# A change to a kernel

A Trainium2 kernel in Tile for eight cores. Each change is traced through the code before it is run; then its result is given, and at the end why.

## The inputs

From the reference program:

~~~python
kernel_name = 'mk_seq_preln_d1_jaxref_r4_ae2892'
~~~

The reference program's inputs, by name, type and shape, before any split over the cores:

~~~text
L0_attn_x: bfloat16 [16, 1024, 256]
L0_attn_W_omega: bfloat16 [256, 256]
L0_attn_b_omega: bfloat16 [256]
L0_attn_log_scale: bfloat16 [256]
L0_attn_ln_gamma: bfloat16 [1024]
L0_attn_ln_beta: bfloat16 [1024]
L0_attn_W1: bfloat16 [512, 1024]
L0_attn_b1: bfloat16 [512]
L0_attn_W2: bfloat16 [256, 512]
L0_attn_b2: bfloat16 [256]
L0_ffn_W1: bfloat16 [1024, 256]
L0_ffn_b1: bfloat16 [1024]
L0_ffn_W2: bfloat16 [256, 1024]
L0_ffn_b2: bfloat16 [256]
~~~

## The kernel

This version passes the check below. Parts that the changes do not touch are left out, as marked.

~~~python
import numpy as np
import ml_dtypes
import concourse.bass as bass
import concourse.tile as tile
from concourse import mybir
from concourse.libnrt import (
    PhysicalAddress,
    get_dma_mask_from_physical,
    logical_to_physical_core_id,
)
BF = mybir.dt.bfloat16
F32 = mybir.dt.float32
# ... lines 13 to 16 left out
PSUM = bass.MemoryType.PSUM
S = 1024
D = 256
EPS = 1e-5
TURN = 65536.0
SIN_SCALE = float(np.float32(2 * np.pi / TURN * (1 - 4e-7)))
CORES = 8
GROUPS = [
# ... lines 25 to 41 left out
def kernel(tc, ins, outs):
# ... lines 43 to 52 left out
    tok_np = np.concatenate(
        [tok[t0 : t0 + n].reshape(128, n // 128, 6) for _, t0, n in GROUPS], axis=1
    ).astype(np.float32)
    col0 = np.cumsum([0] + [n // 128 for _, _, n in GROUPS]).tolist()
    rows_d = nc.inline_tensor(rows_np, name="rows_c")
    tok_d = nc.inline_tensor(tok_np, name="tok_c")
    id_d = nc.inline_tensor(np.eye(128, dtype=ml_dtypes.bfloat16), name="ident_c")
    from contextlib import ExitStack
    with ExitStack() as st:
        cp = st.enter_context(tc.tile_pool(name="consts", bufs=1))
        wn = st.enter_context(tc.tile_pool(name="wnat", bufs=1))
        sp = st.enter_context(tc.tile_pool(name="work", bufs=2))
        sm = st.enter_context(tc.tile_pool(name="small", bufs=3))
        po = st.enter_context(tc.tile_pool(name="outp", bufs=1))
        pmm = st.enter_context(tc.tile_pool(name="pmm", bufs=3, space=PSUM))
        ptr = st.enter_context(tc.tile_pool(name="ptr", bufs=1, space=PSUM))
        ptk = st.enter_context(tc.tile_pool(name="ptk", bufs=2, space=PSUM))
        pom = st.enter_context(tc.tile_pool(name="pom", bufs=2, space=PSUM))
        xt = {}
        def load_x(gi, eng):
            b, t0, n = GROUPS[gi]
            k = n // 128
            t = cp.tile([128, k, D], BF, name=f"x{gi}")
            eng.dma_start(
# ... lines 77 to 101 stand in the diff
        nc.sync.dma_start(
            out=f_n[:, 1, :].rearrange("p (h k) -> p h k", h=2),
            in_=ins["L0_ffn_W2"].rearrange("(h p) k -> p h k", p=128)[
# ... lines 105 to 117 stand in the diff
                out=w1_n[:, q, :], in_=ins["L0_attn_W1"][:, bass.ds(hq * 512, 512)]
            )
            nc.sync.dma_start(
                out=vrow[4 * q : 4 * q + 4, :],
                in_=ins["L0_attn_ln_gamma"].rearrange("(k p) -> k p", p=128)[bass.ds(hq * 4, 4), :],
            )
        g.dma_start(
            out=vrow[8:12, :], in_=ins["L0_attn_ln_beta"].rearrange("(k p) -> k p", p=128)
        )
# ... lines 127 to 144 stand in the diff
            load_x(gi, nc.sync)
        ones_b = cp.tile([128, 1], BF, name="ones_b")
        v.memset(ones_b[:], 1.0)
        ones_f = cp.tile([128, 128], F32, name="ones_f")
# ... lines 149 to 162 stand in the diff
                pe.transpose(t[:, off : off + n], src, ident[:n, :n])
            dst_evac(t[:, :width])
        g.memset(pay[:, 514:516], 0.0)
        dummy = wn.tile([128, 2], F32, name="dummy")
        def prep_vec():
            s.activation(dummy[:, 0:1], halfpi[:], ACT.Exp)
            s.activation(els[:], ls_c[:], ACT.Exp)
            v.tensor_scalar(
                out=els[:], in0=els[:], scalar1=float(TURN / (2 * np.pi)), scalar2=None,
                op0=ALU.mult,
            )
            v.tensor_tensor(out=bvec[:], in0=els[:], in1=bo_c[:], op=ALU.mult)
        def prep_btab(a, b):
            for h in range(2):
                g.tensor_scalar(
                    out=btab[:, h, a:b], in0=btab[:, 1, a:b], scalar1=bvec[:, h : h + 1],
                    scalar2=0.0, op0=ALU.mult, op1=ALU.add,
                )
        def prep_wo():
            wo_s = wn.tile([128, 2, 256], BF, name="wo_s")
            for h in range(2):
                v.tensor_scalar(
                    out=wo_s[:, h, :], in0=wo_n[:, h, :], scalar1=els[:, h : h + 1],
                    scalar2=None, op0=ALU.mult,
                )
            woT = cp.tile([128, 2, 256], BF, name="woT")
            transpose_blocks(
                lambda p: s.copy(out=woT[:].rearrange("p a b -> p (a b)"), in_=p),
                [
                    (kd * 256 + e * 128, 128, wo_s[:, e, kd * 128 : (kd + 1) * 128])
                    for kd in range(2)
                    for e in range(2)
                ],
                512,
            )
            w["woT"] = woT
        vec = cp.tile([128, 20], F32, name="vec")
        vecb = cp.tile([128, 20], BF, name="vecb")
        w1T = wn.tile([128, 1024], BF, name="w1T")
        ps1 = {}
        def prep_w1_tr():
            t = pmm.tile([128, 1024], BF, name="tr", tag="mm")
# ... lines 205 to 217 stand in the diff
            v.tensor_scalar(
                out=gm[:], in0=vec[:, 0:8], scalar1=1.0 / 1024, scalar2=None, op0=ALU.mult
            )
            t = pmm.tile([128, 512], F32, name="mps", tag="mm")
            for k in range(8):
                pe.matmul(
                    t[:, :128], gm[:, k : k + 1].to_broadcast([128, 128]),
                    w1T[:, k * 128 : (k + 1) * 128], start=k == 0, stop=k == 7,
                )
            u = pmm.tile([128, 512], F32, name="cps", tag="mm")
            for k in range(4):
                pe.matmul(
                    u[:, 0:1], w1T[:, k * 128 : (k + 1) * 128], vecb[:, 8 + k : 9 + k],
                    start=k == 0, stop=k == 3,
                )
            ps1["mean"], ps1["c"] = t, u
        def prep_w1():
            for k in range(4):
                v.scalar_tensor_tensor(
                    out=pay[:, k * 128 : (k + 1) * 128], in0=w1T[:, k * 128 : (k + 1) * 128],
                    scalar=vec[:, k : k + 1], in1=ps1["mean"][:, :128],
                    op0=ALU.mult, op1=ALU.subtract,
                )
            c = wn.tile([128, 1], F32, name="chalf")
            v.scalar_tensor_tensor(
                out=c[:], in0=b1_c[:], scalar=0.5, in1=ps1["c"][:, 0:1],
                op0=ALU.mult, op1=ALU.add,
            )
            v.tensor_copy(out=pay[:, 512:513], in_=c[:])
            v.tensor_tensor(
                out=pay[:, 513:514], in0=c[:], in1=pay[:, 512:513], op=ALU.subtract
            )
        asum = wn.tile([128, 2], F32, name="asum")
        part = wn.tile([1, 2], F32, name="part")
        parts = wn.tile([1, CORES, 2], F32, name="parts")
        fq = wn.tile([128, 2, 256], BF, name="fq")
        def prep_abs():
            for q in range(2):
                v.tensor_reduce(
                    out=asum[:, q : q + 1], in_=f_n[:, q, :], axis=mybir.AxisListType.X,
                    op=ALU.add, apply_absolute_value=True,
                )
            t = ptr.tile([128, 16], F32, name="aps", tag="tr")
            pe.matmul(t[0:1, 0:2], ones_f[:, 0:1], asum[:], start=True, stop=True)
            v.tensor_copy(out=part[:], in_=t[0:1, 0:2])
            inc = cc.remote_dma_broadcast_einops(
                parts[:], part[:], remote_sem=cc.sems[NG + 1], repeat="R p f -> S p R f"
            )
            cc.wait_inc(cc.sems[NG + 1], inc, acquire=[parts[:]])
        def prep_quant():
            aps_ = pmm.tile([128, 512], F32, name="aps2", tag="mm")
            aps = aps_[:, :16]
            pe.matmul(
                aps, ones_f[0:1, :], parts[:].rearrange("p r f -> p (r f)"),
                start=True, stop=True,
            )
            tot = wn.tile([128, 2], F32, name="tot")
            v.tensor_reduce(
                out=tot[:], in_=aps.rearrange("p (r f) -> p f r", f=2),
                axis=mybir.AxisListType.X, op=ALU.add,
            )
            th = wn.tile([128, 4], F32, name="th")
            c = 0.5 / float(1024 * 256)
            for q, sg in enumerate((1.0, -1.0)):
                v.tensor_scalar(
                    out=th[:, 2 * q : 2 * q + 2], in0=tot[:], scalar1=sg * c,
                    scalar2=sg * 0.5 * EPS, op0=ALU.mult, op1=ALU.add,
                )
            lo = wn.tile([128, 2, 256], BF, name="qlo")
            hi = wn.tile([128, 2, 256], BF, name="qhi")
            for q in range(2):
                v.tensor_scalar(
                    out=hi[:, q, :], in0=f_n[:, q, :], scalar1=th[:, q : q + 1], scalar2=None,
                    op0=ALU.is_gt,
                )
                v.tensor_scalar(
                    out=lo[:, q, :], in0=f_n[:, q, :], scalar1=th[:, 2 + q : 3 + q],
                    scalar2=None, op0=ALU.is_lt,
                )
# ... lines 297 to 312 stand in the diff
            for q in range(2):
                v.tensor_tensor(
                    out=ca[:, q, :], in0=cv[:, q, :, 512], in1=cv[:, q, :, 513], op=ALU.add
                )
            c1 = cp.tile([128, 4], F32, name="c1")
            v.tensor_tensor(out=c1[:], in0=ca[:, 0, :], in1=ca[:, 1, :], op=ALU.add)
            w["c1"] = c1
            w["fb1"] = vec[:, 12:20]
        G = {gi: {} for gi in range(len(GROUPS))}
        NG = len(GROUPS)
        LAST = NG - 1
# ... lines 324 to 329 stand in the diff
            bst = sm.tile([128, 4, 6], F32, name="bst", tag="bst")
            mv = sm.tile([128, 4, 2], F32, name="mv", tag="mv")
            for i in range(k):
# ... lines 333 to 350 stand in the diff
                    out=xp[:, i, :], in0=xg[:, i, :], scalar1=q["nmean"][:, i : i + 1],
# ... lines 352 to 365 stand in the diff
            xres = sp.tile([128, 4, D], BF, name="xres", tag="xres", bufs=3)
            for i in range(k):
                g.tensor_scalar(
                    out=xres[:, i, :], in0=xg[:, i, :], scalar1=q["r1"][:, i : i + 1],
                    scalar2=q["nb2"][:, i : i + 1], op0=ALU.mult, op1=ALU.add,
                )
                g.tensor_tensor(out=xres[:, i, :], in0=xres[:, i, :], in1=b2r[:], op=ALU.add)
            q["xres"] = xres
        def a_tr(gi):
            t0, N, k, i0 = dims(gi)
            xp = G[gi]["xp"]
            xpT = sp.tile([128, 2, 512], BF, name="xpT", tag="xpT")
            tp = ptr.tile([128, 2, 512], BF, name="tp", tag="tr")
            for i in range(k):
                for h in range(2):
                    pe.transpose(
                        tp[:, h, i * 128 : (i + 1) * 128], xp[:, i, h * 128 : (h + 1) * 128], ident[:]
                    )
            s.copy(
                out=xpT[:, :, :N].rearrange("f h (p i) -> f h i p", i=k),
                in_=tp[:, :, :N].rearrange("f h (i p) -> f h i p", i=k),
            )
            G[gi]["xpT"] = xpT
        def a_om(gi, h):
            t0, N, k, i0 = dims(gi)
            xpT = G[gi]["xpT"]
            if h == 0:
                G[gi]["phi"] = sp.tile([128, 2, 512], I32, name="phi", tag="phi")
            phi = G[gi]["phi"]
            if True:
                om = pom.tile([128, 512], F32, name="om", tag="om")
                for kd in range(2):
                    pe.matmul(
# ... lines 399 to 404 stand in the diff
                    init = G[gi - 1]["phi"][:, h, pN - 1 : pN]
# ... lines 406 to 427 stand in the diff
            G[gi]["Y"] = sp.tile([128, 2, 2, 512], BF, name="Y", tag="Y")
            G[gi]["Y2"] = sp.tile([128, 2, 2, 512], BF, name="Y2", tag="Y2", bufs=1)
        def a_y(gi, j):
            t0, N, k, i0 = dims(gi)
            cm, Y = G[gi]["cm"], G[gi]["Y"]
            for h in range(2):
                init = 0.0
                if t0:
                    pN = GROUPS[gi - 1][2]
                    init = G[gi - 1]["Y"][:, j, h, pN - 1 : pN]
                v.tensor_tensor_scan(
                    Y[:, j, h, :N], ratio[:, t0 : t0 + N], cm[:, j, h, :N], init, ALU.mult, ALU.add
                )
        def a_y2(gi, j):
            t0, N, k, i0 = dims(gi)
            s.activation(G[gi]["Y2"][:, j, :, :N], G[gi]["Y"][:, j, :, :N], ACT.Square)
        def a_ret(gi):
            t0, N, k, i0 = dims(gi)
            Y, cs = G[gi]["Y"], G[gi]["cs"]
            m1 = sp.tile([128, 2, 2, 512], BF, name="m1", tag="m1", bufs=1)
            m2 = sp.tile([128, 2, 2, 512], BF, name="m2", tag="m2", bufs=1)
            R = sp.tile([128, 2, 2, 512], BF, name="R", tag="R")
            f = lambda t: t.rearrange("p a b n -> p (a b) n")
# ... lines 451 to 457 stand in the diff
                )
            v.tensor_tensor(out=R[:, 1, :, :N], in0=m2[:, 0, :, :N], in1=m2[:, 1, :, :N], op=ALU.subtract)
            G[gi]["R"] = R
        def a_stat(gi):
            t0, N, k, i0 = dims(gi)
            q = G[gi]
            cm, R, Y2 = q["cm"], q["R"], q["Y2"]
            ss = ptr.tile([128, 4, 4], F32, name="ss", tag="tr")
            for c, src in ((0, cm), (1, R), (2, Y2)):
                for i in range(k):
                    sl = slice(i, N, k)
                    for u in range(4):
                        pe.matmul(
# ... lines 471 to 476 stand in the diff
            v.tensor_tensor(out=sb[:, :k, 5], in0=sb[:, :k, 2], in1=q["v1"], op=ALU.add)
            v.tensor_tensor(out=sb[:, :k, 4], in0=sb[:, :k, 3], in1=sb[:, :k, 3], op=ALU.mult)
            v.tensor_tensor(out=sb[:, :k, 5], in0=sb[:, :k, 5], in1=sb[:, :k, 4], op=ALU.subtract)
            g.tensor_tensor(out=sb[:, :k, 6], in0=sb[:, :k, 5], in1=mhalf[:, :k], op=ALU.pow)
            AB = sm.tile([128, 4, 2], BF, name="AB", tag="AB")
            for j in range(2):
                g.tensor_tensor(
                    out=AB[:, :k, j], in0=sb[:, :k, 6], in1=tokc[:, i0 : i0 + k, 3 + j], op=ALU.mult
                )
            q["AB"] = AB
        def a_rows(gi):
            t0, N, k, i0 = dims(gi)
            AB = G[gi]["AB"]
            rows = sp.tile([128, 2, 512], BF, name="rows", tag="rows", bufs=1)
            for j in range(2):
                rp_ = pmm.tile([128, 512], F32, name="rowp", tag="mm")
                for i in range(k):
                    pe.matmul(
                        rp_[:, i * 128 : (i + 1) * 128],
                        AB[:, i, j : j + 1].to_broadcast([128, 128]), ident[:],
                        start=True, stop=True,
                    )
                s.copy(
                    out=rows[:, j, :N].rearrange("f (p i) -> f i p", i=k),
                    in_=rp_[:, :N].rearrange("f (i p) -> f i p", i=k),
                )
            G[gi]["rows"] = rows
        def a_cx(gi):
            t0, N, k, i0 = dims(gi)
            q = G[gi]
            rows = q["rows"]
            cx = sp.tile([128, 8, 512], BF, name="cx", tag="cx", bufs=2)
            for j, src in enumerate((q["cm"], q["R"])):
                v.tensor_tensor(
                    out=cx[:, 4 * j : 4 * j + 4, :N],
                    in0=src[:].rearrange("p a b n -> p (a b) n")[:, :, :N],
                    in1=rows[:, j : j + 1, :N].to_broadcast([128, 4, N]), op=ALU.mult,
                )
            q["cx"] = cx
        def m_w1(gi, m):
            t0, N, k, i0 = dims(gi)
            cx = G[gi]["cx"]
            if m == 0:
                G[gi]["h1"] = sp.tile([128, 4, 512], BF, name="h1", tag="h1", bufs=1)
            h1 = G[gi]["h1"]
            z = pmm.tile([128, 512], F32, name="z", tag="mm")
            for kk in range(8):
                pe.matmul(
                    z[:, :N], wcat[:, 2 * m + kk // 4, (kk % 4) * 128 :][:, :128], cx[:, kk, :N],
                    start=kk == 0, stop=kk == 7,
                )
            s.activation(h1[:, m, :N], z[:, :N], ACT.Gelu, bias=w["c1"][:, m : m + 1])
        def m_w2(gi):
            t0, N, k, i0 = dims(gi)
# ... lines 531 to 534 left out
            mv = sm.tile([128, 4, 2], F32, name="mv2", tag="mv2")
# ... lines 536 to 553 left out
            sc = sm.tile([128, 3, 4], F32, name="sc2", tag="sc2")
            ve, rstd, nmean = (sc[:, j, :k] for j in range(3))
# ... lines 556 to 559 left out
        def m_xn(gi):
            t0, N, k, i0 = dims(gi)
            q = G[gi]
            xn = sp.tile([128, 4, D], BF, name="xn", tag="xn", bufs=1)
            for i in range(k):
                (v if gi == LAST else g).tensor_scalar(
                    out=xn[:, i, :], in0=q["x1"][:, i, :], scalar1=q["nmean2"][:, i : i + 1],
                    scalar2=q["rstd2"][:, i : i + 1], op0=ALU.add, op1=ALU.mult,
                )
            q["xn"] = xn
        def m_x1b(gi):
            t0, N, k, i0 = dims(gi)
            q = G[gi]
            x1b = sp.tile([128, 4, D], BF, name="x1b", tag="x1b")
            for i in range(k):
                g.tensor_tensor(out=x1b[:, i, :], in0=q["x1"][:, i, :], in1=fb2r[:], op=ALU.add)
            q["x1b"] = x1b
        def m_tr(gi):
            t0, N, k, i0 = dims(gi)
            xn = G[gi]["xn"]
            xnT = sp.tile([128, 2, 512], BF, name="xnT", tag="xnT")
            tp = ptr.tile([128, 2, 512], BF, name="tp2", tag="tr")
            for i in range(k):
                for h in range(2):
                    pe.transpose(
                        tp[:, h, i * 128 : (i + 1) * 128], xn[:, i, h * 128 : (h + 1) * 128], ident[:]
                    )
            s.copy(out=xnT[:, :, :N], in_=tp[:, :, :N])
            G[gi]["xnT"] = xnT
        def m_f1(gi, part):
            t0, N, k, i0 = dims(gi)
            xnT = G[gi]["xnT"]
            if "hf" not in G[gi]:
                G[gi]["hf"] = sp.tile([128, 8, 512], BF, name="hf", tag="hf", bufs=1)
                G[gi]["o"] = po.tile([128, k, D], BF, name=f"o{gi}")
            hf = G[gi]["hf"]
            for m in part:
# ... lines 597 to 603 stand in the diff
        def m_f2(gi, part):
            t0, N, k, i0 = dims(gi)
            q = G[gi]
            hf, o, x1b = q["hf"], q["o"], q["x1b"]
            a, b = part * k // 2, (part + 1) * k // 2
            if a == b:
                return
            z = ptk.tile([128, 2, 256], F32, name="zo", tag="tk")
# ... lines 612 to 618 stand in the diff
        recv = [
            nc.dram_tensor(f"rv{gi}", [CORES - 1, n, D], BF)
            for gi, (_, _, n) in enumerate(GROUPS)
# ... lines 622 to 629 stand in the diff
                    lg = arm.logical
                    base = lg - lg % CORES
                    node = arm.node_id_4 & 1
                    root = logical_to_physical_core_id(base, node, trn_type="TRN2")
                    yield arm, base, lg % CORES, node, root
            def send(gi):
                o = G[gi]["o"]
                b, t0, N = GROUPS[gi]
                nc.sync.dma_start(
                    out=out[b, t0 : t0 + N, :].rearrange("(p i) d -> p i d", p=128), in_=o[:]
                )
                for arm, base, r, node, root in arms():
                    if r:
                        pa = PhysicalAddress.from_phys(root, node_id=arm.node_id_4)
                        cc.remote_dma(
                            recv[gi][r - 1].rearrange("(p i) d -> p i d", p=128), o[:], remote_sem=cc.sems[gi],
                            pid=pa.pnc, routing_id=pa.rid,
                            dma_engine_mask=get_dma_mask_from_physical(arm.pa.phys, root),
                        )
            def collect(gi):
                b, t0, N = GROUPS[gi]
                for arm, base, r, node, root in arms():
                    if r == 0:
                        total = 0
                        for q in range(1, CORES):
                            src = logical_to_physical_core_id(base + q, node, trn_type="TRN2")
                            total += bin(get_dma_mask_from_physical(src, root)).count("1")
# ... lines 657 to 689 stand in the diff
                        m_f1(i - 1, (0, 1))
                    if F:
                        m_w2(i)
                        m_xn(i)
                    if M:
                        m_f1(i - 1, (2, 3, 4, 5, 6, 7))
                        m_f2(i - 1, 0)
                        m_f2(i - 1, 1)
                    if F:
                        m_x1b(i)
                    if has(i - 2):
                        collect(i - 2)
# ... lines 702 to 785 stand in the diff
                period(i)
            collect(NG - 1)
~~~

## The check

Each version is built for the chip and then run in the instruction-level simulator with its race detector on. The run must end, and the outputs must be finite and agree with the reference within bounds. A version can fail by a data race, a semaphore race, a deadlock, NaN or inf, wrong values, a read of memory that it has not written, or a refusal by the build. The simulator fills memory that was never written with NaN and refuses most reads of bytes that still belong to an earlier tile. Tile gives a tile its slot at its first write; tiles of one tag take their slots in the order in which the code first writes them, while other ready work may be reordered; a deadlock over slots is found when the kernel is built.

## Change 1, to the kernel above

~~~diff
--- before.py
+++ after.py
@@ -77,25 +77,31 @@
                 out=t[:], in_=x[b, t0 : t0 + n, :].rearrange("(p i) d -> p i d", p=128)
             )
             xt[gi] = t
-        pid = nc.sync.partition_id()
-        load_x(0, nc.sync)
-        wo_n = wn.tile([128, 2, 256], BF, name="wo_n")
-        s.dma_start(
-            out=wo_n[:], in_=ins["L0_attn_W_omega"].rearrange("(h p) d -> p h d", p=128)
-        )
-        def colvec(name, k, eng):
-            t = wn.tile([128, k], BF, name=f"cv_{name}")
-            eng.dma_start(out=t[:], in_=ins[name].rearrange("(k p) -> p k", p=128))
-            return t
-        ls_c = colvec("L0_attn_log_scale", 2, s)
-        bo_c = colvec("L0_attn_b_omega", 2, s)
         ident = cp.tile([128, 128], BF, name="ident")
-        nc.sync.dma_start(out=ident[:], in_=id_d[:, :])
         ratio = cp.tile([128, S], F32, name="ratio")
         btab = cp.tile([128, 2, S], F32, name="btab")
         tokc = cp.tile([128, 16, 6], F32, name="tokc")
         vrow = wn.tile([20, 128], BF, name="vrow")
         f_n = wn.tile([128, 2, 256], BF, name="f_n")
+        wo_n = wn.tile([128, 2, 256], BF, name="wo_n")
+        w1_n = wn.tile([128, 2, 512], BF, name="w1_n")
+        w2_n = wn.tile([32, 512], BF, name="w2_n")
+        b1_c = wn.tile([128, 1], BF, name="b1_c")
+        def colvec(name, k, eng):
+            t = wn.tile([128, k], BF, name=f"cv_{name}")
+            eng.dma_start(out=t[:], in_=ins[name].rearrange("(k p) -> p k", p=128))
+            return t
+        load_x(0, nc.sync)
+        nc.sync.dma_start(out=tokc[:], in_=tok_d[:, :, :])
+        s.dma_start(out=wo_n[:], in_=ins["L0_attn_W_omega"].rearrange("(h p) d -> p h d", p=128))
+        ls_c = colvec("L0_attn_log_scale", 2, s)
+        bo_c = colvec("L0_attn_b_omega", 2, s)
+        nc.sync.dma_start(out=ident[:], in_=id_d[:, :])
+        nc.sync.dma_start(
+            out=btab[:, 1, :256], in_=rows_d[1:2, :256].partition_broadcast(128)
+        )
+        pid = nc.sync.partition_id()
+        half = pid % 2
         nc.sync.dma_start(
             out=f_n[:, 0, :], in_=ins["L0_ffn_W1"][bass.ds(pid * 128, 128), :]
         )
@@ -105,13 +111,6 @@
                 :, :, bass.ds(pid * 128, 128)
             ],
         )
-        nc.sync.dma_start(out=tokc[:], in_=tok_d[:, :, :])
-        load_x(1, nc.sync)
-        nc.sync.dma_start(
-            out=btab[:, 1, :256], in_=rows_d[1:2, :256].partition_broadcast(128)
-        )
-        half = pid % 2
-        w1_n = wn.tile([128, 2, 512], BF, name="w1_n")
         for q in range(2):
             hq = half if q == 0 else 1 - half
             nc.sync.dma_start(
@@ -127,18 +126,17 @@
         g.dma_start(
             out=vrow[12:20, :], in_=ins["L0_ffn_b1"].rearrange("(k p) -> k p", p=128)
         )
-        b1_c = wn.tile([128, 1], BF, name="b1_c")
         g.dma_start(out=b1_c[:], in_=ins["L0_attn_b1"].rearrange("(p o) -> p o", o=1))
-        w2_n = wn.tile([32, 512], BF, name="w2_n")
+        load_x(1, nc.sync)
         nc.sync.dma_start(out=w2_n[:], in_=ins["L0_attn_W2"][:, :])
         nc.sync.dma_start(out=ratio[:, :256], in_=rows_d[0:1, :256].partition_broadcast(128))
         nc.sync.dma_start(
             out=btab[:, 1, 256:], in_=rows_d[1:2, 256:].partition_broadcast(128)
         )
-        nc.sync.dma_start(out=ratio[:, 256:], in_=rows_d[0:1, 256:].partition_broadcast(128))
         load_x(2, nc.sync)
         b2r = cp.tile([128, 256], BF, name="b2r")
         nc.sync.dma_start(out=b2r[:], in_=ins["L0_attn_b2"][:].partition_broadcast(128))
+        nc.sync.dma_start(out=ratio[:, 256:], in_=rows_d[0:1, 256:].partition_broadcast(128))
         fb2r = cp.tile([128, 256], BF, name="fb2r")
         nc.sync.dma_start(out=fb2r[:], in_=ins["L0_ffn_b2"][:].partition_broadcast(128))
         for gi in range(3, len(GROUPS)):
@@ -149,14 +147,16 @@
         v.memset(ones_f[:], 1.0)
         halfpi = cp.tile([128, 1], F32, name="halfpi")
         v.memset(halfpi[:], float(np.pi / 2))
-        mhalf = cp.tile([128, 8], F32, name="mhalf")
+        mhalf = cp.tile([128, 16], F32, name="mhalf")
         v.memset(mhalf[:], -0.5)
         w = {}
         els = cp.tile([128, 2], F32, name="els")
         bvec = cp.tile([128, 2], F32, name="bvec")
-        FW, F1O, F2O, W2O = 1156, 516, 772, 1028
-        pay = cp.tile([128, FW], BF, name="pay")
-        wcat = cp.tile([128, CORES, FW], BF, name="wcat")
+        W2O, AW, F1O, F2O, BW = 516, 644, 0, 256, 512
+        pay = cp.tile([128, AW], BF, name="pay")
+        payb = cp.tile([128, BW], BF, name="payb")
+        wcat = cp.tile([128, CORES, AW], BF, name="wcat")
+        fcat = cp.tile([128, CORES, BW], BF, name="fcat")
         def transpose_blocks(dst_evac, blocks, width):
             t = pmm.tile([128, 1024], BF, name="tr", tag="mm")
             for off, n, src in blocks:
@@ -205,13 +205,17 @@
             pe.transpose(t[:, :20], vrow[:], ident[:20, :20])
             v.tensor_copy(out=vec[:], in_=t[:, :20])
             v.tensor_copy(out=vecb[:], in_=t[:, :20])
+        def prep_w1_half(q, e):
             transpose_blocks(
-                lambda p: s.copy(out=w1T[:], in_=p),
-                [
-                    (k * 128, 128, w1_n[:, k // 4, (k % 4) * 128 :][:, :128])
-                    for k in range(8)
-                ],
-                1024,
+                lambda p: e(out=w1T[:, q * 512 : (q + 1) * 512], in_=p),
+                [(k * 128, 128, w1_n[:, q, k * 128 : (k + 1) * 128]) for k in range(4)],
+                512,
+            )
+        def prep_w2_tr():
+            transpose_blocks(
+                lambda p: s.copy(out=pay[:, W2O:], in_=p),
+                [(k * 32, 32, w2_n[:, k * 128 : (k + 1) * 128]) for k in range(4)],
+                128,
             )
         def prep_w1_mean():
             gm = wn.tile([128, 8], BF, name="gm")
@@ -297,16 +301,22 @@
             v.tensor_tensor(out=fq[:], in0=hi[:], in1=lo[:], op=ALU.subtract)
         def prep_f_tr():
             transpose_blocks(
-                lambda p: s.copy(out=pay[:, F1O:], in_=p),
-                [(q * 128, 128, fq[:, q // 2, (q % 2) * 128 :][:, :128]) for q in range(4)]
-                + [(512 + k * 32, 32, w2_n[:, k * 128 : (k + 1) * 128]) for k in range(4)],
-                FW - F1O,
-            )
-        def gather_weights():
+                lambda p: s.copy(out=payb[:], in_=p),
+                [(q * 128, 128, fq[:, q // 2, (q % 2) * 128 :][:, :128]) for q in range(4)],
+                512,
+            )
+        def gather(dst, src, sem):
             inc = cc.remote_dma_broadcast_einops(
-                wcat[:], pay[:], remote_sem=cc.sems[NG], repeat="R p f -> S p R f"
-            )
-            cc.wait_inc(cc.sems[NG], inc, acquire=[wcat[:]])
+                dst[:], src[:], remote_sem=sem, repeat="R p f -> S p R f"
+            )
+            cc.wait_inc(sem, inc, acquire=[dst[:]])
+        def warm(n):
+            t = ptk.tile([128, 512], F32, name="warm", tag="tk")
+            for _ in range(n):
+                pe.matmul(
+                    t[:], w["woT"][:, 0, :128], w["woT"][:].rearrange("p a b -> p (a b)"),
+                    start=True, stop=True,
+                )
         def prep_bias():
             ca = wn.tile([128, 2, 4], F32, name="ca")
             cv = wcat[:].rearrange("p (m two) f -> p two m f", two=2)
@@ -324,6 +334,13 @@
         def dims(gi):
             b, t0, N = GROUPS[gi]
             return t0, N, N // 128, col0[gi]
+        lnt = cp.tile([128, 8, 16], F32, name="lnt")
+        junk = wn.tile([128, 2, D], BF, name="junk")
+        sums = cp.tile([128, 2, 16], F32, name="sums")
+        def ln_views(gi):
+            t0, N, k, i0 = dims(gi)
+            names = ("ve", "rstd", "rp", "nmean", "r1", "nb2", "v1", "var")
+            G[gi].update({n: lnt[:, j, i0 : i0 + k] for j, n in enumerate(names)})
         def a_ln(gi):
             t0, N, k, i0 = dims(gi)
             xg = xt[gi]
@@ -333,18 +350,55 @@
                 v.bn_stats(out=bst[:, i, :], in_=xg[:, i, :])
             for i in range(k):
                 v.bn_aggr(out=mv[:, i, :], in_=bst[:, i, :])
-            sc = sm.tile([128, 8, 4], F32, name="sc", tag="sc")
-            ve, rstd, rp, nmean, r1, nb2, v1, t1 = (sc[:, j, :k] for j in range(8))
-            mean, var = mv[:, :k, 0], mv[:, :k, 1]
+            ln_views(gi)
+            q = G[gi]
+            q["var"] = mv[:, :k, 1]
+            g.tensor_scalar(out=q["ve"], in0=q["var"], scalar1=1.0, scalar2=EPS, op0=ALU.mult, op1=ALU.add)
+            g.tensor_tensor(out=q["rstd"], in0=q["ve"], in1=mhalf[:, :k], op=ALU.pow)
+            v.tensor_scalar(out=q["nmean"], in0=mv[:, :k, 0], scalar1=-1.0, scalar2=None, op0=ALU.mult)
+        def ln_cols(i0, i1, e):
+            ve, rstd, rp, nmean, r1, nb2, v1, var = (lnt[:, j, i0:i1] for j in range(8))
+            e.tensor_tensor(out=rp, in0=rstd, in1=tokc[:, i0:i1, 4], op=ALU.mult)
+        def ln_rest(gi0, gi1):
+            i0, i1 = col0[gi0], col0[gi1]
+            ve, rstd, rp, nmean, r1, nb2, v1, var = (lnt[:, j, i0:i1] for j in range(8))
+            if gi1 - gi0 == 1:
+                var = G[gi0]["var"]
+            g.tensor_scalar(out=r1, in0=rstd, scalar1=1.0, scalar2=1.0, op0=ALU.mult, op1=ALU.add)
+            g.tensor_tensor(out=nb2, in0=nmean, in1=rstd, op=ALU.mult)
+            g.tensor_tensor(out=v1, in0=rstd, in1=rstd, op=ALU.mult)
+            g.tensor_tensor(out=v1, in0=v1, in1=var, op=ALU.mult)
+            g.tensor_scalar(out=v1, in0=v1, scalar1=0.25, scalar2=EPS, op0=ALU.mult, op1=ALU.add)
+        def ln_sums(gi, i):
+            c = col0[gi] + i
+            s.activation(junk[:, 0, :], xt[gi][:, i, :], ACT.Copy, accum_out=sums[:, 0, c : c + 1])
+            s.activation(junk[:, 1, :], xt[gi][:, i, :], ACT.Square, accum_out=sums[:, 1, c : c + 1])
+        def ln_batch(gi0, gi1):
+            i0, i1 = col0[gi0], col0[gi1]
+            for gi in range(gi0, gi1):
+                ln_views(gi)
+            ve, rstd, rp, nmean, r1, nb2, v1, var = (lnt[:, j, i0:i1] for j in range(8))
+            g.tensor_scalar(
+                out=nmean, in0=sums[:, 0, i0:i1], scalar1=-1.0 / D, scalar2=0.0,
+                op0=ALU.mult, op1=ALU.add,
+            )
+            g.tensor_tensor(out=r1, in0=nmean, in1=nmean, op=ALU.mult)
+            g.tensor_scalar(
+                out=ve, in0=sums[:, 1, i0:i1], scalar1=1.0 / D, scalar2=0.0,
+                op0=ALU.mult, op1=ALU.add,
+            )
+            g.tensor_tensor(out=var, in0=ve, in1=r1, op=ALU.subtract)
+            g.tensor_scalar(out=var, in0=var, scalar1=0.0, scalar2=0.0, op0=ALU.max, op1=ALU.add)
             g.tensor_scalar(out=ve, in0=var, scalar1=1.0, scalar2=EPS, op0=ALU.mult, op1=ALU.add)
-            g.tensor_tensor(out=rstd, in0=ve, in1=mhalf[:, :k], op=ALU.pow)
-            v.tensor_scalar(out=nmean, in0=mean, scalar1=-1.0, scalar2=None, op0=ALU.mult)
-            G[gi].update(r1=r1, nb2=nb2, v1=v1, t1=t1, rstd=rstd, rp=rp, nmean=nmean, var=var)
+            g.tensor_tensor(out=rstd, in0=ve, in1=mhalf[:, : i1 - i0], op=ALU.pow)
+            ln_cols(i0, i1, g)
+            ln_rest(gi0, gi1)
         def a_xp(gi):
             t0, N, k, i0 = dims(gi)
             xg, q = xt[gi], G[gi]
             e = v if gi < 1 else g
-            e.tensor_tensor(out=q["rp"], in0=q["rstd"], in1=tokc[:, i0 : i0 + k, 4], op=ALU.mult)
+            if gi < 3:
+                ln_cols(i0, i0 + k, e)
             xp = sp.tile([128, 4, D], BF, name="xp", tag="xp", bufs=2)
             for i in range(k):
                 e.tensor_scalar(
@@ -352,14 +406,6 @@
                     scalar2=q["rp"][:, i : i + 1], op0=ALU.add, op1=ALU.mult,
                 )
             q["xp"] = xp
-            r1, nb2, v1, t1, rstd, nmean, var = (
-                q[n] for n in ("r1", "nb2", "v1", "t1", "rstd", "nmean", "var")
-            )
-            g.tensor_scalar(out=r1, in0=rstd, scalar1=1.0, scalar2=1.0, op0=ALU.mult, op1=ALU.add)
-            g.tensor_tensor(out=nb2, in0=nmean, in1=rstd, op=ALU.mult)
-            g.tensor_tensor(out=t1, in0=rstd, in1=rstd, op=ALU.mult)
-            g.tensor_tensor(out=t1, in0=t1, in1=var, op=ALU.mult)
-            g.tensor_scalar(out=v1, in0=t1, scalar1=0.25, scalar2=EPS, op0=ALU.mult, op1=ALU.add)
         def a_xres(gi):
             t0, N, k, i0 = dims(gi)
             xg, q = xt[gi], G[gi]
@@ -399,6 +445,12 @@
                         om[:, :N], w["woT"][:, kd, h * 128 : (h + 1) * 128], xpT[:, kd, :N],
                         start=kd == 0, stop=kd == 1,
                     )
+                G[gi]["om", h] = om
+        def a_scan(gi):
+            t0, N, k, i0 = dims(gi)
+            phi = G[gi]["phi"]
+            for h in range(2):
+                om = G[gi]["om", h]
                 init = 0.0
                 if t0:
                     pN = GROUPS[gi - 1][2]
@@ -406,22 +458,25 @@
                 v.tensor_tensor_scan(
                     phi[:, h, :N], btab[:, h, t0 : t0 + N], om[:, :N], init, ALU.add, ALU.add
                 )
-        def a_sin(gi):
+        def a_ab(gi):
             t0, N, k, i0 = dims(gi)
             phi = G[gi]["phi"]
             low = phi[:].bitcast(I16).rearrange("p h (n two) -> p h n two", two=2)[:, :, :N, 0]
-            cs = sp.tile([128, 2, 2, 512], BF, name="cs", tag="cs")
             ab = sp.tile([128, 2, 512], F32, name="ab", tag="ab", bufs=1)
             s.activation(ab[:, :, :N], low, ACT.Abs)
-            s.activation(cs[:, 0, :, :N], ab[:, :, :N], ACT.Sin, scale=-SIN_SCALE, bias=halfpi[:])
-            s.activation(cs[:, 1, :, :N], low, ACT.Sin, scale=SIN_SCALE)
+            G[gi].update(ab=ab, low=low)
+        def a_cs(gi):
+            t0, N, k, i0 = dims(gi)
+            cs = sp.tile([128, 2, 2, 512], BF, name="cs", tag="cs")
+            s.activation(cs[:, 0, :, :N], G[gi]["ab"][:, :, :N], ACT.Sin, scale=-SIN_SCALE, bias=halfpi[:])
+            s.activation(cs[:, 1, :, :N], G[gi]["low"], ACT.Sin, scale=SIN_SCALE)
             G[gi]["cs"] = cs
         def a_cm(gi):
             t0, N, k, i0 = dims(gi)
             cs, xpT = G[gi]["cs"], G[gi]["xpT"]
             cm = sp.tile([128, 2, 2, 512], BF, name="cm", tag="cm")
             for j in range(2):
-                v.tensor_tensor(
+                (g if j and gi != LAST else v).tensor_tensor(
                     out=cm[:, j, :, :N], in0=cs[:, j, :, :N], in1=xpT[:, :, :N], op=ALU.mult
                 )
             G[gi]["cm"] = cm
@@ -451,7 +506,7 @@
             v.tensor_tensor(
                 out=f(m1[:])[:, :, :N], in0=f(Y[:])[:, :, :N], in1=f(cs[:])[:, :, :N], op=ALU.mult
             )
-            v.tensor_tensor(out=R[:, 0, :, :N], in0=m1[:, 0, :, :N], in1=m1[:, 1, :, :N], op=ALU.add)
+            g.tensor_tensor(out=R[:, 0, :, :N], in0=m1[:, 0, :, :N], in1=m1[:, 1, :, :N], op=ALU.add)
             for j in range(2):
                 v.tensor_tensor(
                     out=m2[:, j, :, :N], in0=Y[:, 1 - j, :, :N], in1=cs[:, j, :, :N], op=ALU.mult
@@ -471,6 +526,11 @@
                             ss[:, i, c : c + 1], src[:, u // 2, u % 2, sl], ones_b[:],
                             start=u == 0, stop=u == 3,
                         )
+            q["ss"] = ss
+        def a_var(gi):
+            t0, N, k, i0 = dims(gi)
+            q = G[gi]
+            ss = q["ss"]
             sb = sm.tile([128, 4, 8], F32, name="sb", tag="sb")
             v.tensor_tensor(out=sb[:, :k, 0:3], in0=ss[:, :k, 0:3], in1=tokc[:, i0 : i0 + k, 0:3], op=ALU.mult)
             v.tensor_tensor(out=sb[:, :k, 3], in0=sb[:, :k, 0], in1=sb[:, :k, 1], op=ALU.add)
@@ -597,7 +657,7 @@
                 z = pmm.tile([128, 512], F32, name="zf", tag="mm")
                 for kd in range(2):
                     pe.matmul(
-                        z[:, :N], wcat[:, m, F1O + kd * 128 : F1O + (kd + 1) * 128], xnT[:, kd, :N],
+                        z[:, :N], fcat[:, m, F1O + kd * 128 : F1O + (kd + 1) * 128], xnT[:, kd, :N],
                         start=kd == 0, stop=kd == 1,
                     )
                 s.activation(hf[:, m, :N], z[:, :N], ACT.Relu, bias=w["fb1"][:, m : m + 1])
@@ -612,7 +672,7 @@
             for i in range(a, b):
                 for kk in range(8):
                     pe.matmul(
-                        z[:, i - a, :], hf[:, kk, i * 128 : (i + 1) * 128], wcat[:, kk, F2O:W2O],
+                        z[:, i - a, :], hf[:, kk, i * 128 : (i + 1) * 128], fcat[:, kk, F2O:BW],
                         start=kk == 0, stop=kk == 7,
                     )
             v.tensor_tensor(out=o[:, a:b, :], in0=z[:, : b - a, :], in1=x1b[:, a:b, :], op=ALU.add)
@@ -622,8 +682,8 @@
         ]
         with tc.collective(
             replica_groups=[list(range(CORES))],
-            shared_outs=[wcat[:], parts[:]] + [r[:, :, :] for r in recv],
-            sems=len(GROUPS) + 2,
+            shared_outs=[wcat[:], fcat[:], parts[:]] + [r[:, :, :] for r in recv],
+            sems=len(GROUPS) + 3,
         ) as cc, tc.manual_schedule():
             def arms():
                 for arm in tc.SwitchCoreId([mybir.EngineType.Pool], n=512):
@@ -657,33 +717,23 @@
                         cc.wait_entry_barrier(synchronizes=[recv[gi][:, :, :]])
                         cc.wait_inc(cc.sems[gi], total, acquire=[recv[gi][:, :, :]])
                 with tc.If(pid == 0):
-                    nc.sync.dma_start(
-                        out=out[2 + b :: 2, t0 : t0 + N, :].rearrange("q n d -> q (n d)"),
-                        in_=recv[gi][:, :, :].rearrange("q n d -> q (n d)"),
-                    )
+                    for c in range(0, N, 128):
+                        nc.sync.dma_start(
+                            out=out[2 + b :: 2, t0 + c : t0 + c + 128, :].rearrange("q n d -> q (n d)"),
+                            in_=recv[gi][:, c : c + 128, :].rearrange("q n d -> q (n d)"),
+                        )
             def has(i):
                 return 0 <= i < NG
             def period(i, skip=False):
                 F, M = has(i), has(i - 1)
                 P1, P2, P3 = (has(i + j) for j in (1, 2, 3))
-                if P1 and not skip:
-                    a_cm(i + 1)
-                    a_y(i + 1, 0)
-                if F:
-                    m_w1(i, 0)
-                if M:
-                    m_tr(i - 1)
-                if P1 and not skip:
-                    a_y(i + 1, 1)
-                if F:
-                    m_w1(i, 1)
-                if P2:
-                    a_tr(i + 2)
-                if P1:
-                    a_xres(i + 1)
-                    a_ret(i + 1)
                 if not P1:
                     if F:
+                        m_w1(i, 0)
+                    if M:
+                        m_tr(i - 1)
+                    if F:
+                        m_w1(i, 1)
                         m_w1(i, 2)
                         m_w1(i, 3)
                     if M:
@@ -702,84 +752,114 @@
                     if M:
                         send(i - 1)
                     return
+                if not skip:
+                    a_cm(i + 1)
+                m_w1(i, 0)
+                if P2:
+                    a_tr(i + 2)
                 if M:
-                    m_f1(i - 1, (0, 1))
-                if F:
-                    m_w1(i, 2)
+                    m_xn(i - 1)
+                a_y(i + 1, 0)
+                m_w1(i, 1)
+                a_y(i + 1, 1)
                 if P2:
                     a_om(i + 2, 0)
                     a_om(i + 2, 1)
+                if M:
+                    m_tr(i - 1)
                 a_y2(i + 1, 0)
+                a_ret(i + 1)
+                m_w1(i, 2)
+                a_y2(i + 1, 1)
+                if M:
+                    m_f1(i - 1, (0, 1))
+                if P2:
+                    a_scan(i + 2)
+                a_stat(i + 1)
+                if M:
+                    m_x1b(i - 1)
+                a_var(i + 1)
+                m_w1(i, 3)
+                if P2:
+                    a_ab(i + 2)
                 if M:
                     m_f1(i - 1, (2, 3))
-                a_y2(i + 1, 1)
-                if F:
-                    m_w1(i, 3)
-                if P3:
-                    a_ln(i + 3)
+                a_xres(i + 1)
+                a_rows(i + 1)
+                a_cx(i + 1)
                 if M:
-                    m_f1(i - 1, (4, 5))
-                a_stat(i + 1)
+                    m_f1(i - 1, (4, 5, 6, 7))
+                m_w2(i)
+                if P2:
+                    a_cs(i + 2)
                 if P3:
                     a_xp(i + 3)
                 if M:
-                    m_f1(i - 1, (6, 7))
-                if P2:
-                    a_sin(i + 2)
-                if F:
-                    m_w2(i)
-                a_rows(i + 1)
-                if M:
                     m_f2(i - 1, 0)
-                if F:
-                    m_xn(i)
-                a_cx(i + 1)
-                if F:
-                    m_x1b(i)
                 if has(i - 2):
                     collect(i - 2)
                 if M:
                     m_f2(i - 1, 1)
                     send(i - 1)
+                if not has(i + 2):
+                    m_xn(i)
+                    m_x1b(i)
             a_ln(0)
             prep_vec()
             prep_wo()
             prep_btab(0, 256)
-            s.activation(dummy[:, 1:2], halfpi[:], ACT.Sin)
             a_xp(0)
             a_tr(0)
-            prep_abs()
-            a_ln(1)
+            s.activation(dummy[:, 1:2], halfpi[:], ACT.Sin)
             a_om(0, 0)
             a_om(0, 1)
+            prep_abs()
+            a_scan(0)
+            prep_w1_tr()
+            prep_w1_half(0, s.copy)
+            a_ab(0)
+            a_cs(0)
+            prep_w1_half(1, v.tensor_copy)
+            a_ln(1)
             a_xp(1)
-            prep_w1_tr()
+            prep_w2_tr()
             prep_w1_mean()
+            prep_w1()
+            gather(wcat, pay, cc.sems[NG])
+            a_cm(0)
+            ln_rest(0, 1)
+            a_tr(1)
             prep_btab(256, S)
-            a_sin(0)
-            prep_quant()
-            prep_w1()
-            prep_f_tr()
-            gather_weights()
-            a_tr(1)
-            a_cm(0)
             a_y(0, 0)
             a_y(0, 1)
+            a_om(1, 0)
+            a_om(1, 1)
             a_y2(0, 0)
             a_y2(0, 1)
-            a_om(1, 0)
-            a_om(1, 1)
+            a_ret(0)
+            a_scan(1)
+            warm(5)
+            a_stat(0)
+            a_var(0)
+            a_ab(1)
+            prep_quant()
+            warm(5)
+            a_rows(0)
+            a_cs(1)
+            prep_f_tr()
+            gather(fcat, payb, cc.sems[NG + 2])
+            warm(3)
+            a_ln(2)
+            a_cx(0)
+            a_cm(1)
+            a_xp(2)
             a_xres(0)
-            a_ret(0)
-            a_sin(1)
-            a_stat(0)
-            a_cm(1)
-            a_y(1, 0)
-            a_rows(0)
-            a_cx(0)
-            a_ln(2)
-            a_xp(2)
-            a_y(1, 1)
+            ln_rest(1, 2)
+            ln_rest(2, 3)
+            for gi in range(3, NG):
+                for i in range(GROUPS[gi][2] // 128):
+                    ln_sums(gi, i)
+            ln_batch(3, NG)
             prep_bias()
             period(0, skip=True)
             for i in range(1, NG + 1):
~~~

### Trace

1. The hunks, in order.
- Loads are reordered and tiles are declared earlier. `pid` and `half` move later on `nc.sync`, and `mhalf` grows to 16 columns.
- `pay`/`wcat` (1156 wide) split into `pay`/`wcat` (644) and `payb`/`fcat` (512).
- `prep_w1_half`, `prep_w2_tr`, a shorter `prep_f_tr`, `gather(dst, src, sem)` and `warm` are added.
- Layer-norm scalars move from `sc` to a constant tile `lnt`. `ln_sums` and `ln_batch` serve groups 3 and up.
- `a_om` splits off `a_scan`, `a_sin` becomes `a_ab` and `a_cs`, and `a_stat` splits off `a_var`.
- Half of `a_cm` and one add in `a_ret` go to GpSimd.
- FFN weights are read from `fcat`. `shared_outs` gains `fcat`, and sems become `len(GROUPS) + 3`.
- `collect` stores in chunks of 128 tokens. `period` and the prologue are reordered.

2. Loads. `half = pid % 2` still precedes `hq = half if q == 0 else 1 - half`, and `pid` precedes both `f_n` loads. `w1_n`, `w2_n` and `b1_c` keep their DMAs, and `ratio[:, 256:]` and `load_x(1)` only move. Every tile keeps a writer.

3. Payload coverage: is any byte of `pay` sent unwritten? `prep_w1` writes 0..511, 512 and 513; `g.memset(pay[:, 514:516], 0.0)` writes 514 and 515; `prep_w2_tr` writes `pay[:, W2O:]`, 516..643, which is 4 blocks of 32. The total is 644 = AW. `payb` gets four blocks of 128 = 512 = BW. All of it is written before its `gather`.

4. Readers. `m_w1` takes `wcat` columns 0..511, and `prep_bias` takes 512 and 513. `m_f1` reads `fcat` at kd*128, last 128..255, and `m_f2` reads 256..511. Blocks q=0,1 of `fq` are W1 and q=2,3 are W2, so the offsets match. The W2 reader in `m_w2` is left out; `W2O` still names the start of a 128-wide block.

5. `prep_w1_half(q, e)`: q=0 fills `w1T` 0..511 and q=1 fills 512..1023, from `w1_n[:, q, k*128:...]`, the same mapping as `k // 4, k % 4`. Both calls precede `prep_w1_mean`, and `prep_w1_tr` supplies `vec` first. The transposes sit in a 2 KiB "mm" bank as bf16, at even unit-step runs.

6. Semaphores: `cc.sems[NG]` for wcat, NG+1 for parts, NG+2 for fcat, 0..NG-1 for recv. The largest index, NG+2, fits NG+3 entries. Does one wait see two gathers' increments? Each of the three has its own semaphore and a single wait with its own `inc`. Each core sends before it waits, and `pay` depends on no remote data, so no cross-core cycle forms. `payb` depends only on `parts`, gathered earlier in every core's order.

7. Layer norm. Groups 0..2: `a_ln` writes ve, rstd and nmean; `ln_cols` in `a_xp` writes rp; `ln_rest` writes r1, nb2 and v1. `var` is a view of `mv`, tag bufs=3, with exactly three `a_ln` calls, so no slot is reused. `ln_rest(0, 1)` precedes `a_var(0)` (v1) and `a_xres(0)`; `ln_rest(1, 2)` precedes period 0's `a_var(1)`. For groups 3 and up, `ln_sums` fills columns col0[3]..15 and `ln_batch` derives nmean, r1 as a temporary square, var clamped at 0, then rstd and rp. r1 is overwritten only after var has used it. `a_xp(3)` comes in period 0, after `ln_batch`. With 16 columns, `mhalf[:, : i1 - i0]` fits. Accumulators are F32; `junk` is bf16 but only a discarded output.

8. New GpSimd operands: `cs`, `xpT`, `cm`, `m1`, `R`, `lnt` and `sums` are all SBUF. The Trainium skill on PSUM says GpSimd cannot touch PSUM; no PSUM operand moved there, as `a_scan` and `a_var` read `om` and `ss` on VectorE.

9. PSUM slots. "om" has bufs=2: `a_om(g,0)` and `a_om(g,1)` hold both until `a_scan(g)`. Does another `a_om` fall between? Prologue: om(0), scan(0), om(1), scan(1). Period i: om(i+2), then scan(i+2). None falls between. "tr" has bufs=1: between `a_stat` and `a_var` stands only `m_x1b` on GpSimd, so `ss` is freed before the next `a_tr` or `m_tr`. `prep_abs` evacuates `aps` before `a_tr(1)`. "mm" with 3 slots holds mean and c until `prep_w1`, called directly after. `warm` writes a full 2 KiB "tk" bank that is never read and is released after its matmuls. PSUM pools still sum to 3+1+2+2 = 8 banks.

10. SBUF slots. `ab` bufs=1: ab(g), cs(g), then ab(g+1). phi bufs=2: scan(g) reads phi(g-1) and replaces phi(g-2), whose readers all precede. cs bufs=2: cs(2) in period 0 replaces cs(0), last read in `a_ret(0)`. xpT(2) replaces xpT(0), read in `a_cm(0)`. cx(i+1) is written after `m_w1(i, 3)`. `Y2`, `m1` and `rows` are consumed within their own stage.

11. Delayed `m_xn`. For i up to NG-3, xn(i) is written in period i+1 before `m_tr(i)`. At i = NG-2, `has(i + 2)` is false, so xn and x1b are written at the end of that period, after `m_tr(NG-3)` and `m_f2(NG-3)`. Period NG-1 takes the `not P1` path and begins with `m_tr(NG-2)` on that xn. Is x1 overwritten early? `m_xn(i-1)` and `m_x1b(i-1)` both precede `m_w2(i)`, so even one slot would do. Each group is served exactly once.

12. First scan: `a_scan(0)` follows only `prep_btab(0, 256)`, and `a_scan(1)` follows `prep_btab(256, S)`. This keeps the order that the old `a_om` had, so each scan still sees the same scaled columns.

13. `collect`: c = 0, 128, … < N. Source [7, 128, 256] and `out[2 + b :: 2, ...]` have equal shapes, and the chunks are disjoint and cover N. The `acquire` still names all of `recv[gi]`, so each slice follows it.

14. Space: wcat+fcat use 8·(644+512)·2 = 18496 B, as before, and pay+payb also match. `lnt`, `junk` and `sums` add about 1.6 KiB, less `sc`; growth is small.

15. Forecast: no fault has surfaced. The riskiest access is period NG-1's `m_tr(NG-2)` on the delayed `xn`, closed by `if not has(i + 2): m_xn(i)`. A pass is expected, with residual doubt over left-out `m_w2` lines.

Verdict before the run: it passes the check (chance of passing: 82 in 100).

### Result

The version passed the check.

## Why change 1 passed

A near version read memory that it had not written, or went out of bounds:

~~~text
concourse.bass_interp.WorkerFailure: Worker process crashed during simulation: 5 (exit code 1), 6 (exit code 1), 8 (exit code 1)
Worker 5 raised RuntimeError: Attempt to read data for sbuf tensor lnt_195 (id: 45) accessed memory that's uninitialized
(The other workers' errors are in this exception's `raised`, and on stderr.)
~~~

From that version to this one:

~~~diff
--- before.py
+++ after.py
@@ -828,4 +828,5 @@
             gather(wcat, pay, cc.sems[NG])
             a_cm(0)
+            ln_rest(0, 1)
             a_tr(1)
             prep_btab(256, S)
@@ -853,5 +854,4 @@
             a_cm(1)
             a_xp(2)
-            ln_rest(0, 1)
             a_xres(0)
             ln_rest(1, 2)
~~~

The fragile point is the scalar `v1` of group 0. After the change it lives in the constant tile `lnt`; only `ln_rest` or `ln_batch` fills that row, while `a_xp` now yields just `rp` through `ln_cols`. In the parent, `a_xp` computed `v1` itself, so it was always ready before `a_stat`. Now `a_var(0)` reads it in `in1=q["v1"]`, and that call stands in the prologue between `a_stat(0)` and `a_ab(1)`.

The rule comes from the code and the check: dependencies follow the order in which the code writes the instructions, and memory never written may as a rule not be read. `ln_rest(0, 1)` stands right after `a_cm(0)`, ahead of `a_var(0)`, so GpSimd's write of `v1` precedes VectorE's read.

In the near version the same call stood after `a_xp(2)`, behind `a_var(0)`. The read had no earlier writer to wait for, and the run stopped with uninitialized bytes in "sbuf tensor lnt_195". The message names the tensor and not the reader; the code leaves only `v1` in `a_var(0)`, since the other rows that only `ln_rest` fills for group 0, r1 and nb2, are read in `a_xres(0)`, which follows the call in both versions.

On a chip. No chip run of this version is shown, and a pass in the simulator leaves that open.

The trace in hindsight. Step 7 decided it: "`ln_rest(0, 1)` precedes `a_var(0)` (v1) and `a_xres(0)`", and its part on `a_var(0)` is exactly the order the near version broke. Two details of the trace are false, neither of them bearing on the result. Step 1 says that `half` moves later, but it now stands ahead of the `f_n` loads and of `load_x(1, nc.sync)`, which it followed before; only `pid` moves later. Step 11 says that period NG-1 begins with `m_tr(NG-2)`, but `m_w1(i, 0)` stands before it. The recounts hold: 516 + 128 = 644 for `pay`, 512 for `payb`, 8 · 1156 · 2 = 18496 bytes, eight PSUM banks, and NG+2 as the largest index in NG+3 semaphores. Step 15 names the delayed `xn` as the riskiest access, whereas the near version shows the early read of `v1` to be the one that breaks; that is a ranking, and step 7 had already closed it. The pass settles the doubt left over the `m_w2` lines, which are left out.

To carry over. When scalars move out of the function that computed them into a shared tile filled by a separate call, check that the call is written before the first reader of each row, above all in a hand-ordered prologue.
